# Startup semaphore accounting between the constant writers and the tensor engine in a hand-synchronised four-layer graph network stack

A Trainium2 kernel in raw Bass, reviewed for correctness before it was run.

## The reference

~~~python
import numpy as np
import jax
import jax.numpy as jnp
def _softmax(x, axis=-1):
    return jax.nn.softmax(x, axis=axis)
def _gelu(x):
    return jax.nn.gelu(x, approximate=True)
def _silu(x):
    return jax.nn.silu(x)
def _sigmoid(x):
    return jax.nn.sigmoid(x)
def _layernorm(x, axis=-1, eps=1e-05):
    m = jnp.mean(x, axis=axis, keepdims=True)
    v = jnp.var(x, axis=axis, keepdims=True)
    return (x - m) / jnp.sqrt(v + eps)
def _scatter_add(tgt, idx, src, axis=0):
    return tgt.at[idx].add(src)
def _segment_sum(src, seg, n):
    return jax.ops.segment_sum(src, seg, n)
kernel_name = 'mk_adj_resnorm_d4_adj_r2_817e0f'
def setup_inputs(seed: int=0):
    np.random.seed(seed)
    _w = jnp.asarray
    def _rec_inputs():
        import jax
        import jax.numpy as jnp
        _gk = jax.random.key(seed)
        x = -0.001003 + 1 * jax.random.normal(jax.random.fold_in(_gk, 1), (2048, 256), jnp.float32)
        _w = (1.0 + jnp.arange(2048, dtype=jnp.float32)) ** (-0.5)
        _w = _w / _w.mean()
        _pij = jnp.clip(0.0078125 * _w[:, None] * _w[None, :], 0.0, 1.0)
        _a = jax.random.uniform(jax.random.fold_in(_gk, 2), (2048, 2048)) < _pij
        _a = jnp.logical_or(_a, jnp.eye(2048, dtype=bool))
        _af = _a.astype(jnp.float32)
        adj = _af
        return (x, adj)
    x, adj = _rec_inputs()
    def _L0_gnn_setup():
        import jax, jax.numpy as jnp
        import numpy as np
        N, F, H = (1536, 256, 4)
        D = F // H
        ALPHA = 0.5
        EPS = 1e-06
        def _batchnorm(x, gamma, beta):
            m = jnp.mean(x, axis=0)
            v = jnp.var(x, axis=0)
            return (x - m) * jax.lax.rsqrt(v + EPS) * gamma + beta
        def _masked_softmax(scores, mask):
            s = jnp.where(mask, scores, -jnp.inf)
            att = jax.nn.softmax(s, axis=-1)
            return jnp.where(mask, att, 0.0)
        def _mlp_block(x, Wm, bm, g, b):
            h = jax.nn.elu(x @ Wm.T + bm) + x
            return _batchnorm(h, g, b)
        key = jax.random.key(seed)
        ks = jax.random.split(key, 12)
        X = jax.random.normal(ks[0], (N, F), dtype=jnp.float32)
        eye = jnp.eye(N, dtype=jnp.float32)
        local = (jax.random.uniform(ks[1], (N, N)) < 32.0 / N).astype(jnp.float32)
        local = jnp.clip(local + eye, 0.0, 1.0)
        longr = (jax.random.uniform(ks[2], (N, N)) < 16.0 / N).astype(jnp.float32)
        longr = jnp.clip(longr + eye, 0.0, 1.0)
        W = jax.random.normal(ks[3], (H, D, D), dtype=jnp.float32) * 0.1
        V = jax.random.normal(ks[4], (H, 2, D, 1), dtype=jnp.float32) * 0.1
        return {'X': X, 'local_pattern': local, 'long_range_pattern': longr, 'W': W, 'V': V, 'enc_bn_gamma': jnp.ones((F,), jnp.float32), 'enc_bn_beta': jnp.zeros((F,), jnp.float32), 'enc_mlp_W': jax.random.normal(ks[5], (F, F), dtype=jnp.float32) * 0.02, 'enc_mlp_b': jnp.zeros((F,), jnp.float32), 'enc_mlp_bn_gamma': jnp.ones((F,), jnp.float32), 'enc_mlp_bn_beta': jnp.zeros((F,), jnp.float32), 'dec_mlp_W': jax.random.normal(ks[6], (F, F), dtype=jnp.float32) * 0.02, 'dec_mlp_b': jnp.zeros((F,), jnp.float32), 'dec_mlp_bn_gamma': jnp.ones((F,), jnp.float32), 'dec_mlp_bn_beta': jnp.zeros((F,), jnp.float32)}
    _L0_gnn_all = _L0_gnn_setup()
    _L0_gnn_in = {k: v for k, v in _L0_gnn_all.items() if k in ('W', 'V', 'enc_bn_gamma', 'enc_bn_beta', 'enc_mlp_W', 'enc_mlp_b', 'enc_mlp_bn_gamma', 'enc_mlp_bn_beta', 'dec_mlp_W', 'dec_mlp_b', 'dec_mlp_bn_gamma', 'dec_mlp_bn_beta')}
    del _L0_gnn_all
    def _L1_gnn_setup():
        import jax, jax.numpy as jnp
        import numpy as np
        N = 4096
        DIN = 256
        DOUT = 256
        key = jax.random.key(seed)
        k1, k2, k3 = jax.random.split(key, 3)
        H_in = jax.random.normal(k1, (N, DIN), dtype=jnp.float32)
        u = jax.random.uniform(k2, (N, N), dtype=jnp.float32)
        upper = (u < 0.005).astype(jnp.float32)
        upper = jnp.triu(upper, k=1)
        A = upper + upper.T
        limit = np.sqrt(6.0 / (DIN + DOUT)).astype(np.float32)
        W = jax.random.uniform(k3, (DIN, DOUT), dtype=jnp.float32, minval=-limit, maxval=limit)
        return {'H_in': H_in, 'A': A, 'W': W}
    _L1_gnn_all = _L1_gnn_setup()
    _L1_gnn_in = {k: v for k, v in _L1_gnn_all.items() if k in ('W',)}
    del _L1_gnn_all
    def _L2_gnn_setup():
        import jax, jax.numpy as jnp
        import numpy as np
        N = 4096
        DIM_IN = 256
        DIM_Q = 256
        DIM_K = 256
        key = jax.random.key(seed)
        ks = jax.random.split(key, 9)
        s = 0.02
        return {'x': jax.random.normal(ks[0], (N, DIM_IN), dtype=jnp.float32), 'adj_matrix': jax.random.normal(ks[1], (N, N), dtype=jnp.float32), 'spatial_matrix': jax.random.normal(ks[2], (N, N), dtype=jnp.float32), 'Wq': jax.random.normal(ks[3], (DIM_IN, DIM_Q), dtype=jnp.float32) * s, 'bq': jax.random.normal(ks[4], (DIM_Q,), dtype=jnp.float32) * s, 'Wk': jax.random.normal(ks[5], (DIM_IN, DIM_K), dtype=jnp.float32) * s, 'bk': jax.random.normal(ks[6], (DIM_K,), dtype=jnp.float32) * s, 'Wv': jax.random.normal(ks[7], (DIM_IN, DIM_K), dtype=jnp.float32) * s, 'bv': jax.random.normal(ks[8], (DIM_K,), dtype=jnp.float32) * s}
    _L2_gnn_all = _L2_gnn_setup()
    _L2_gnn_in = {k: v for k, v in _L2_gnn_all.items() if k in ('Wq', 'bq', 'Wk', 'bk', 'Wv', 'bv')}
    del _L2_gnn_all
    def _L3_gnn_setup():
        import jax, jax.numpy as jnp
        import numpy as np
        EPS = 1e-08
        key = jax.random.key(seed)
        k1, k2, k3, k4 = jax.random.split(key, 4)
        N, IN, OUT = (4096, 256, 256)
        x = jax.random.normal(k1, (N, IN), dtype=jnp.float32)
        adj = jax.random.uniform(k2, (N, N), dtype=jnp.float32)
        W = jax.random.normal(k3, (OUT, IN), dtype=jnp.float32) * (1.0 / np.sqrt(IN))
        b = jax.random.normal(k4, (OUT,), dtype=jnp.float32) * 0.01
        return {'x': x, 'adj': adj, 'W': W, 'b': b}
    _L3_gnn_all = _L3_gnn_setup()
    _L3_gnn_in = {k: v for k, v in _L3_gnn_all.items() if k in ('W', 'b')}
    del _L3_gnn_all
    return {'x': x, 'adj': adj, 'L0_gnn_W': _L0_gnn_in['W'], 'L0_gnn_V': _L0_gnn_in['V'], 'L0_gnn_enc_bn_gamma': _L0_gnn_in['enc_bn_gamma'], 'L0_gnn_enc_bn_beta': _L0_gnn_in['enc_bn_beta'], 'L0_gnn_enc_mlp_W': _L0_gnn_in['enc_mlp_W'], 'L0_gnn_enc_mlp_b': _L0_gnn_in['enc_mlp_b'], 'L0_gnn_enc_mlp_bn_gamma': _L0_gnn_in['enc_mlp_bn_gamma'], 'L0_gnn_enc_mlp_bn_beta': _L0_gnn_in['enc_mlp_bn_beta'], 'L0_gnn_dec_mlp_W': _L0_gnn_in['dec_mlp_W'], 'L0_gnn_dec_mlp_b': _L0_gnn_in['dec_mlp_b'], 'L0_gnn_dec_mlp_bn_gamma': _L0_gnn_in['dec_mlp_bn_gamma'], 'L0_gnn_dec_mlp_bn_beta': _L0_gnn_in['dec_mlp_bn_beta'], 'L1_gnn_W': _L1_gnn_in['W'], 'L2_gnn_Wq': _L2_gnn_in['Wq'], 'L2_gnn_bq': _L2_gnn_in['bq'], 'L2_gnn_Wk': _L2_gnn_in['Wk'], 'L2_gnn_bk': _L2_gnn_in['bk'], 'L2_gnn_Wv': _L2_gnn_in['Wv'], 'L2_gnn_bv': _L2_gnn_in['bv'], 'L3_gnn_W': _L3_gnn_in['W'], 'L3_gnn_b': _L3_gnn_in['b']}
def reference(x, adj, L0_gnn_W, L0_gnn_V, L0_gnn_enc_bn_gamma, L0_gnn_enc_bn_beta, L0_gnn_enc_mlp_W, L0_gnn_enc_mlp_b, L0_gnn_enc_mlp_bn_gamma, L0_gnn_enc_mlp_bn_beta, L0_gnn_dec_mlp_W, L0_gnn_dec_mlp_b, L0_gnn_dec_mlp_bn_gamma, L0_gnn_dec_mlp_bn_beta, L1_gnn_W, L2_gnn_Wq, L2_gnn_bq, L2_gnn_Wk, L2_gnn_bk, L2_gnn_Wv, L2_gnn_bv, L3_gnn_W, L3_gnn_b):
    import jax
    import jax.numpy as jnp
    def _L0_gnn_ref(X, local_pattern, long_range_pattern, W, V, enc_bn_gamma, enc_bn_beta, enc_mlp_W, enc_mlp_b, enc_mlp_bn_gamma, enc_mlp_bn_beta, dec_mlp_W, dec_mlp_b, dec_mlp_bn_gamma, dec_mlp_bn_beta):
        import jax, jax.numpy as jnp
        import numpy as np
        N, F, H = (1536, 256, 4)
        D = F // H
        ALPHA = 0.5
        EPS = 1e-06
        def _batchnorm(x, gamma, beta):
            m = jnp.mean(x, axis=0)
            v = jnp.var(x, axis=0)
            return (x - m) * jax.lax.rsqrt(v + EPS) * gamma + beta
        def _masked_softmax(scores, mask):
            s = jnp.where(mask, scores, -jnp.inf)
            att = jax.nn.softmax(s, axis=-1)
            return jnp.where(mask, att, 0.0)
        def _mlp_block(x, Wm, bm, g, b):
            h = jax.nn.elu(x @ Wm.T + bm) + x
            return _batchnorm(h, g, b)
        n = X.shape[0]
        Xh = X.reshape(n, H, D).transpose(1, 0, 2)
        Xw = jnp.einsum('hnd,hde->hne', Xh, W)
        f1 = jnp.einsum('hnd,hd->hn', Xw, V[:, 0, :, 0])
        f2 = jnp.einsum('hnd,hd->hn', Xw, V[:, 1, :, 0])
        sig = jax.nn.sigmoid(f1[:, :, None] + f2[:, None, :])
        lmask = (local_pattern != 0)[None]
        gmask = (long_range_pattern != 0)[None]
        local_att = _masked_softmax(local_pattern[None] * sig, lmask)
        long_att = _masked_softmax(long_range_pattern[None] * sig, gmask)
        att = ALPHA * long_att + (1.0 - ALPHA) * local_att
        Xa = jnp.einsum('hij,hjd->hid', att, Xw)
        Xc = Xa.transpose(1, 0, 2).reshape(n, F)
        Xn = _batchnorm(Xc, enc_bn_gamma, enc_bn_beta)
        emb = _mlp_block(Xn, enc_mlp_W, enc_mlp_b, enc_mlp_bn_gamma, enc_mlp_bn_beta)
        Yh = emb.reshape(n, H, D).transpose(1, 0, 2)
        Y = jnp.einsum('hij,hjd->hid', att, Yh)
        Y = jnp.einsum('hnd,hed->hne', Y, W)
        Yc = Y.transpose(1, 0, 2).reshape(n, F)
        Yc = jax.nn.elu(Yc)
        out = _mlp_block(Yc, dec_mlp_W, dec_mlp_b, dec_mlp_bn_gamma, dec_mlp_bn_beta)
        return out
    def _L1_gnn_ref(H_in, A, W):
        import jax, jax.numpy as jnp
        import numpy as np
        N = 4096
        DIN = 256
        DOUT = 256
        A_ = A + jnp.eye(A.shape[0], dtype=A.dtype)
        d_inv_sqrt = jax.lax.rsqrt(A_.sum(axis=1))
        A_norm = A_ * d_inv_sqrt[:, None] * d_inv_sqrt[None, :]
        H_out = jnp.matmul(jnp.matmul(A_norm, H_in), W)
        return jax.nn.relu(H_out)
    def _L2_gnn_ref(x, adj_matrix, spatial_matrix, Wq, bq, Wk, bk, Wv, bv):
        import jax, jax.numpy as jnp
        import numpy as np
        N = 4096
        DIM_IN = 256
        DIM_Q = 256
        DIM_K = 256
        query = x @ Wq + bq
        key = x @ Wk + bk
        value = x @ Wv + bv
        scale = 1.0 / jnp.sqrt(jnp.asarray(query.shape[-1], dtype=query.dtype))
        a = query @ key.T * scale
        a = a + adj_matrix + spatial_matrix
        attn = jax.nn.softmax(a, axis=-1)
        return attn @ value
    def _L3_gnn_ref(x, adj, W, b):
        import jax, jax.numpy as jnp
        import numpy as np
        EPS = 1e-08
        deg = adj.sum(axis=1)
        dis = (deg + EPS) ** (-0.5)
        a_norm = dis[:, None] * adj * dis[None, :]
        h = a_norm @ x
        return h @ W.T + b
    x = _layernorm(x + _L0_gnn_ref(x, adj, adj, L0_gnn_W, L0_gnn_V, L0_gnn_enc_bn_gamma, L0_gnn_enc_bn_beta, L0_gnn_enc_mlp_W, L0_gnn_enc_mlp_b, L0_gnn_enc_mlp_bn_gamma, L0_gnn_enc_mlp_bn_beta, L0_gnn_dec_mlp_W, L0_gnn_dec_mlp_b, L0_gnn_dec_mlp_bn_gamma, L0_gnn_dec_mlp_bn_beta), axis=-1)
    x = _layernorm(x + _L1_gnn_ref(x, adj, L1_gnn_W), axis=-1)
    x = _layernorm(x + _L2_gnn_ref(x, adj, adj, L2_gnn_Wq, L2_gnn_bq, L2_gnn_Wk, L2_gnn_bk, L2_gnn_Wv, L2_gnn_bv), axis=-1)
    x = _layernorm(x + _L3_gnn_ref(x, adj, L3_gnn_W, L3_gnn_b), axis=-1)
    return x
_drawn_inputs = setup_inputs
def setup_inputs(seed=0):
    import zlib
    import numpy as np
    out = dict(_drawn_inputs(seed))
    spreads = {'L0_gnn_enc_bn_gamma': (1.0, 0.2),
     'L0_gnn_enc_bn_beta': (0.0, 2.0),
     'L0_gnn_enc_mlp_b': (0.0, 0.8),
     'L0_gnn_enc_mlp_bn_gamma': (1.0, 0.2),
     'L0_gnn_enc_mlp_bn_beta': (0.0, 0.423),
     'L0_gnn_dec_mlp_b': (0.0, 0.706),
     'L0_gnn_dec_mlp_bn_gamma': (1.0, 0.2),
     'L0_gnn_dec_mlp_bn_beta': (0.0, 0.1)}
    factors = {'L2_gnn_Wq': 8.0, 'L2_gnn_bq': 8.0, 'L2_gnn_Wk': 8.0, 'L2_gnn_bk': 64.0, 'L3_gnn_b': 6.589}
    for name, (base, spread) in spreads.items():
        noise = np.random.default_rng([zlib.crc32(name.encode()), seed]).standard_normal(out[name].shape)
        drawn = base * np.exp(spread * noise) if base else spread * noise
        out[name] = jnp.asarray(drawn.astype(out[name].dtype))
    for name, factor in factors.items():
        out[name] = (out[name] * factor).astype(out[name].dtype)
    return out
~~~

## The kernel before

This version deadlocked:

~~~text
DeadlockException: Deadlock detected!
simulate(): machine quiescent with 70 timeline(s) still parked — deadlock:
  core 0 I-146: parked on SemWait { wait: SyncWait { sync_type: semaphore, id: 155, ant_name: Some("var_ready"), wait_mode: sem_ge_imm, wait_value: Some(1), wait_reg: None }, receive_overhead_ns: 35 }
  core 0 I-148: parked on DeviceAcquire { device: Engine { engine: Pool, component: WAIT_STAGE }, role: OTHER, parts: DeviceParts { mask: 65535, mode: 0 } }
  core 0 I-150: parked on DeviceAcquire { device: Engine { engine: Pool, component: WAIT_STAGE }, role: OTHER, parts: DeviceParts { mask: 65535, mode: 0 } }
  core 0 I-152: parked on DeviceAcquire { device: Engine { engine: Pool, component: WAIT_STAGE }, role: OTHER, parts: DeviceParts { mask: 65535, mode: 0 } }
  core 0 I-154: parked on DeviceAcquire { device: Engine { engine: Pool, component: WAIT_STAGE }, role: OTHER, parts: DeviceParts { mask: 65535, mode: 0 } }
  core 0 I-156: parked on DeviceAcquire { device: Engine { engine: Pool, component: WAIT_STAGE }, role: OTHER, parts: DeviceParts { mask: 65535, mode: 0 } }
  core 0 I-158: parked on DeviceAcquire { device: Engine { engine: Pool, component: WAIT_STAGE }, role: OTHER, parts: DeviceParts { mask: 65535, mode: 0 } }
  core 0 I-160: parked on DeviceAcquire { device: Engine { engine: Pool, component: WAIT_STAGE }, role: OTHER, parts: DeviceParts { mask: 65535, mode: 0 } }
[cut]
~~~

~~~python
from contextlib import ExitStack
import concourse.bass as bass
from concourse import mybir
ACT = mybir.ActivationFunctionType
ALU = mybir.AluOpType
AX = mybir.AxisListType
F32 = mybir.dt.float32
BF16 = mybir.dt.bfloat16
P = 128
N = 2048
F = 256
H = 4
D = F // H
NB = N // P
FB = F // P
CH = 512
NC = N // CH
BPC = CH // P
EPS_BN = 1e-6
EPS_LN = 1e-5
EPS_DEG = 1e-8
TINY = 1e-30
PER_BANK = 6
HEAD_BANKS = 3
W_ENC, W_DEC, W_L1, W_Q, W_K, W_V, W_L3 = range(7)
G_ENC, B_ENC, BIAS_ENC, G_ENC2, B_ENC2, BIAS_DEC, G_DEC, B_DEC, BIAS_Q, BIAS_K = range(10)
def gnn_stack(nc, x, xT, adjT, wbd, wtbd, v0rep, v1, weights, params, rows, out):
    with ExitStack() as ctx:
        def sb(name, shape, dt=F32):
            return ctx.enter_context(nc.sbuf_tensor(name, shape, dt))
        def sem(name):
            return ctx.enter_context(nc.semaphore(name))
        adj_t = sb("adj_t", [P, NB, N], BF16)
        f1_all = sb("f1_all", [P, H * N])
        big = sb("big", [P, 4 * N])
        node_b = sb("node_b", [P, NB * H * (D + 1)])
        node_a = sb("node_a", [P, NB * F])
        x_now = sb("x_now", [P, NB, F])
        w_all = sb("w_all", [P, 7, FB, F])
        wbd_s = sb("wbd_s", [P, FB, P])
        wtbd_s = sb("wtbd_s", [P, FB, P])
        v0_s = sb("v0_s", [P, H, P])
        v1_s = sb("v1_s", [P, FB, 2])
        par = sb("par", [P, 10, FB])
        row_s = sb("row_s", [P, 2, F])
        ident = sb("ident", [P, P])
        eye_b = sb("eye_b", [P, P], BF16)
        two_b = sb("two_b", [P, P], BF16)
        zeros_b = sb("zeros_b", [P, CH], BF16)
        ones_b = sb("ones_b", [P, 1], BF16)
        minus_half = sb("minus_half", [P, NB])
        f2_half = sb("f2_half", [P, NB, H])
        deg = sb("deg", [P, NB])
        deg1 = sb("deg1", [P, NB])
        deg3 = sb("deg3", [P, NB])
        dinv1 = sb("dinv1", [P, NB])
        dinv3 = sb("dinv3", [P, NB])
        sums = sb("sums", [P, 2, NB])
        rinv = sb("rinv", [P, H, NB])
        bn_st = sb("bn_st", [P, FB, NC, 6])
        bn_mv = sb("bn_mv", [P, FB, 2])
        bn_ve = sb("bn_ve", [P, FB])
        bn_rs = sb("bn_rs", [P, FB])
        bn_a = sb("bn_a", [P, FB])
        bn_t = sb("bn_t", [P, FB])
        bn_b = sb("bn_b", [P, FB])
        ln_st = sb("ln_st", [P, NB, 6])
        ln_mv = sb("ln_mv", [P, NB, 2])
        ln_ve = sb("ln_ve", [P, NB])
        ln_rs = sb("ln_rs", [P, NB])
        q_blk = sb("q_blk", [P, 2, FB, P])
        neg_max = sb("neg_max", [P, 2])
        row_sum = sb("row_sum", [P, NB])
        row_inv = sb("row_inv", [P, NB])
        feat_1 = big[:, 0:2 * N].rearrange("p (c n) -> p c n", c=FB)
        feat_2 = big[:, 2 * N:4 * N].rearrange("p (c n) -> p c n", c=FB)
        att = big[:, :].rearrange("p (k n) -> p k n", k=4)
        xw = node_b[:, :].rearrange("p (b h e) -> p b h e", b=NB, h=H)
        yh = node_b[:, 0:NB * F].rearrange("p (b f) -> p b f", b=NB)
        feat_3 = node_b[:, 0:NB * F].rearrange("p (c n) -> p c n", c=FB)
        e_tmp = node_b[:, 0:2 * CH].rearrange("p (k n) -> p k n", k=2)
        r_tmp = node_b[:, 2 * CH:4 * CH].rearrange("p (k n) -> p k n", k=2)
        nodes = node_a[:, :].rearrange("p (b f) -> p b f", b=NB)
        adj_row = node_a[:, :].rearrange("p (k n) -> p k n", k=2)
        f1 = f1_all[:, :].rearrange("p (h n) -> p h n", h=H)
        parts = big[:, 0:3 * NB * F // 2].bitcast(BF16).rearrange("p (s b f) -> p s b f", s=3, b=NB)
        prob = f1_all[:, 0:2 * N].rearrange("p (k n) -> p k n", k=2)
        prob_t = f1_all[:, 2 * N:4 * N].rearrange("p (k b i) -> p k b i", k=2, b=NB)
        ps = ctx.enter_context(nc.psum_tensor("ps", [P, 8, CH], F32))
        in_x = sem("in_x")
        in_w = sem("in_w")
        adj_in = [sem("adj_in0"), sem("adj_in1")]
        adj_cast = sem("adj_cast")
        consts = sem("consts")
        const_a = sem("const_a")
        full = {}
        kept = {}
        for st in ("xwT", "xw", "f1", "f2", "deg", "xcT", "enc", "emb", "yT", "yw", "dec", "l0",
                   "ax1", "z1", "x2T", "qk", "v", "ax3", "z3"):
            full[st] = sem("full_" + st)
            kept[st] = sem("kept_" + st)
        elu_e = sem("elu_e")
        elu_r = sem("elu_r")
        elu_free = sem("elu_free")
        elu_done = sem("elu_done")
        dve = sem("dve")
        tanh_done = sem("tanh_done")
        exp_done = sem("exp_done")
        mask_done = sem("mask_done")
        att_free = sem("att_free")
        acc_kept = sem("acc_kept")
        var_ready = sem("var_ready")
        rstd_ready = sem("rstd_ready")
        bn_done = sem("bn_done")
        ln_done = sem("ln_done")
        part_ready = sem("part_ready")
        q_ready = sem("q_ready")
        s_full = sem("s_full")
        max_ready = sem("max_ready")
        p_ready = sem("p_ready")
        t_full = sem("t_full")
        t_act = sem("t_act")
        t_dve = sem("t_dve")
        o_full = sem("o_full")
        o_kept = sem("o_kept")
        mean_inv = sem("mean_inv")
        out_done = sem("out_done")
        block = ctx.enter_context(nc.Block())
        @block.sync
        def _(sp):
            sp.dma_start(feat_1, xT.rearrange("(c p) n -> p c n", p=P)).then_inc(in_x, 16)
            sp.dma_start(wbd_s[:], wbd.rearrange("c p e -> p c e")).then_inc(in_x, 16)
            sp.dma_start(v0_s[:], v0rep.rearrange("h p e -> p h e")).then_inc(in_x, 16)
            sp.dma_start(v1_s[:], v1.rearrange("c p e -> p c e")).then_inc(in_x, 16)
            for s in range(2):
                sp.dma_start(adj_row[:, s, :], adjT[s * P:(s + 1) * P, :]).then_inc(adj_in[s], 16)
            with sp.Fori(1, NB // 2) as m:
                for s in range(2):
                    sp.wait_ge(adj_cast, 2 * m + s - 1)
                    sp.dma_start(adj_row[:, s, :], adjT[bass.ds((2 * m + s) * P, P), :]).then_inc(adj_in[s], 16)
            out_v = out.rearrange("(b p) f -> p b f", p=P)
            for g in range(4):
                sp.wait_ge(ln_done, 3 * NB + 4 * g + 4)
                sp.dma_start(out_v[:, 4 * g:4 * g + 4, :], x_now[:, 4 * g:4 * g + 4, :]).then_inc(out_done, 16)
            sp.wait_ge(out_done, 64)
        @block.gpsimd
        def _(pool):
            pool.memset(ident[:], 0.0).then_inc(const_a, 1)
            pool.memset(eye_b[:], 0.0).then_inc(const_a, 1)
            pool.memset(two_b[:], 0.0).then_inc(const_a, 1)
            pool.memset(zeros_b[:], 0.0).then_inc(consts, 1)
            pool.memset(ones_b[:], 1.0).then_inc(att_free, 4)
            pool.memset(minus_half[:], -0.5).then_inc(const_a, 1)
            pool.wait_ge(const_a, 4)
            for m, v in ((ident, 1.0), (eye_b, 1.0), (two_b, 2.0)):
                pool.affine_select(out=m[:], in_=m[:], compare_op=ALU.not_equal, fill=v, base=0,
                                   pattern=[[-1, P]], channel_multiplier=1).then_inc(consts, 1)
            with pool.Fori(0, NB // 2) as m:
                for s in range(2):
                    pool.wait_ge(adj_in[s], 16 * m + 16)
                    pool.tensor_copy(adj_t[:, bass.ds(2 * m + s, 1), :], adj_row[:, bass.ds(s, 1), :]).then_inc(adj_cast, 1)
            n = 0
            def power(dst, src, width):
                nonlocal n
                n += 1
                pool.wait_ge(var_ready, n)
                pool.tensor_tensor(dst, src, minus_half[:, 0:width], ALU.pow).then_inc(rstd_ready, 1)
            power(bn_rs[:], bn_ve[:], FB)
            power(bn_rs[:], bn_ve[:], FB)
            power(bn_rs[:], bn_ve[:], FB)
            power(dinv1[:], deg1[:], NB)
            power(dinv3[:], deg3[:], NB)
            power(ln_rs[:], ln_ve[:], NB)
            power(ln_rs[:], ln_ve[:], NB)
            pool.wait_ge(kept["qk"], 8)
            for b in range(2):
                pool.tensor_copy(q_blk[:, b], feat_2[:, :, b * P:(b + 1) * P]).then_inc(q_ready, 1)
            with pool.Fori(1, NB // 2) as m:
                for b in range(2):
                    pool.wait_ge(s_full, 2 * m + b - 1)
                    pool.tensor_copy(q_blk[:, b], feat_2[:, :, bass.ds((2 * m + b) * P, P)]).then_inc(q_ready, 1)
            power(ln_rs[:], ln_ve[:], NB)
            power(ln_rs[:], ln_ve[:], NB)
        @block.scalar
        def _(act):
            act.dma_start(par[:], params).then_inc(in_w, 16)
            act.dma_start(w_all[:], weights).then_inc(in_w, 16)
            act.dma_start(wtbd_s[:], wtbd.rearrange("c p e -> p c e")).then_inc(in_w, 16)
            act.dma_start(row_s[:], rows).then_inc(in_w, 16)
            act.dma_start(x_now[:], x.rearrange("(b p) f -> p b f", p=P)).then_inc(in_w, 16)
            def drain(st, dsts):
                for k, (dst, src) in enumerate(dsts):
                    act.wait_ge(full[st], k + 1)
                    act.activation(dst, src, ACT.Copy).then_inc(kept[st], 1)
            def feat_dst(buf):
                return [(buf[:, c, i * CH:(i + 1) * CH], ps[:, c * NC + i, :])
                        for c in range(FB) for i in range(NC)]
            drain("xwT", feat_dst(feat_2))
            drain("f1", [(f1[:, h, i * CH:(i + 1) * CH], ps[:, (h * NC + i) % 8, :])
                         for h in range(H) for i in range(NC)])
            def attention(ps_no, pair):
                g0 = 64 * ps_no + 32 * pair
                with act.Fori(0, NB // 2) as m:
                    def tanh(k):
                        h = 2 * pair + k % 2
                        act.wait_ge(att_free, 4 * m + (g0 + k + 1))
                        act.activation(att[:, k, :], f1[:, h, :], ACT.Tanh, scale=0.5,
                                       bias=f2_half[:, bass.ds(2 * m + k // 2, 1), h]).then_inc(tanh_done, 1)
                    def expo(k):
                        act.wait_ge(tanh_done, 4 * m + (g0 + k + 1))
                        act.activation(att[:, k, :], att[:, k, :], ACT.Exp, scale=0.5).then_inc(exp_done, 1)
                    tanh(0)
                    tanh(1)
                    expo(0)
                    tanh(2)
                    expo(1)
                    tanh(3)
                    expo(2)
                    expo(3)
            act.wait_ge(kept["f1"], H * NC)
            act.wait_ge(kept["f2"], 1)
            attention(0, 0)
            attention(0, 1)
            drain("xcT", feat_dst(feat_1))
            elu_n = 0
            def elu_parts(st, bias):
                nonlocal elu_n
                for k in range(8):
                    b = par[:, bias, k // NC:k // NC + 1] if bias is not None else 0.0
                    act.wait_ge(full[st], k + 1)
                    if elu_n >= 2:
                        act.wait_ge(elu_free, elu_n - 1)
                    e = act.activation(e_tmp[:, elu_n % 2, :], ps[:, k, :], ACT.Exp, bias=b)
                    e.then_inc(elu_e, 1)
                    act.activation(r_tmp[:, elu_n % 2, :], ps[:, k, :], ACT.Relu, bias=b).then_inc(kept[st], 1)
                    elu_n += 1
            act.wait_ge(in_w, 80)
            elu_parts("enc", BIAS_ENC)
            drain("emb", [(yh[:, 2 * k:2 * k + 2, :], ps[:, k, :].rearrange("p (b f) -> p b f", b=2)) for k in range(8)])
            attention(1, 0)
            attention(1, 1)
            drain("yT", feat_dst(feat_1))
            elu_parts("yw", None)
            elu_parts("dec", BIAS_DEC)
            def drain_ax(st):
                with act.Fori(0, NC) as m:
                    for c in range(FB):
                        act.wait_ge(full[st], FB * m + (c + 1))
                        act.activation(feat_3[:, c:c + 1, bass.ds(m * CH, CH)], ps[:, bass.ds(FB * m + c, 1), :],
                                       ACT.Copy).then_inc(kept[st], 1)
            drain_ax("ax1")
            drain("x2T", feat_dst(feat_1))
            def softmax_exp(ib, b):
                act.wait_ge(max_ready, ib + 1)
                act.activation(prob[:, b, :], ps[:, 0:4, :], ACT.Exp, bias=neg_max[:, b:b + 1],
                               accum_out=row_sum[:, bass.ds(ib, 1)]).then_inc(p_ready, 1)
            def drains(ib, b):
                for q, bank in ((0, 4), (2, 6)):
                    act.wait_ge(t_full, 4 * ib + q + 1)
                    act.activation(prob_t[:, b, q * BPC:(q + 1) * BPC, :],
                                   ps[:, bank, :].rearrange("p (k i) -> p k i", k=BPC),
                                   ACT.Copy).then_inc(t_act, 1)
            softmax_exp(0, 0)
            with act.Fori(0, NB // 2 - 1) as m:
                drains(2 * m, 0)
                softmax_exp(2 * m + 1, 1)
                drains(2 * m + 1, 1)
                softmax_exp(2 * m + 2, 0)
            drains(NB - 2, 0)
            softmax_exp(NB - 1, 1)
            drains(NB - 1, 1)
            drain_ax("ax3")
        @block.vector
        def _(v):
            steps = 0
            def step(ins):
                nonlocal steps
                steps += 1
                ins.then_inc(dve, 1)
                v.wait_ge(dve, steps)
            v.memset(xw[:, :, :, D:D + 1], 1.0).then_inc(consts, 1)
            for k in range(8):
                v.wait_ge(full["xw"], k + 1)
                v.tensor_copy(xw[:, 2 * k:2 * k + 2, :, 0:D],
                              ps[:, k, :].rearrange("p (b h d) -> p b h d", b=2, h=H)).then_inc(kept["xw"], 1)
            v.wait_ge(full["f2"], 1)
            v.tensor_scalar(f2_half[:], ps[:, 7, 0:NB * H].rearrange("p (b h) -> p b h", h=H), 0.5, None,
                            ALU.mult).then_inc(kept["f2"], 1)
            def mask(ps_no, pair):
                g0 = 64 * ps_no + 32 * pair
                with v.Fori(0, NB // 2) as m:
                    for k in range(4):
                        if ps_no == 0 and pair == 0 and k % 2 == 0:
                            v.wait_ge(adj_cast, 2 * m + k // 2 + 1)
                        v.wait_ge(exp_done, 4 * m + (g0 + k + 1))
                        v.tensor_tensor(att[:, k:k + 1, :], att[:, k:k + 1, :], adj_t[:, bass.ds(2 * m + k // 2, 1), :],
                                        ALU.mult).then_inc(mask_done, 1)
            def take_heads(ps_no, pair):
                wid = D + 1 if ps_no == 0 else D
                v.wait_ge(att_free, 4 + 64 * ps_no + 32 * pair + 32)
                groups = [(h2, b3, PER_BANK * b3, min(NB - PER_BANK * b3, PER_BANK))
                          for h2 in range(2) for b3 in range(HEAD_BANKS)]
                def acc(h2, b3, cnt):
                    return ps[:, HEAD_BANKS * h2 + b3, 0:cnt * wid].rearrange("p (b e) -> p b e", e=wid)
                if ps_no == 0:
                    for h2, b3, i0, cnt in groups:
                        ins = v.tensor_scalar(sums[:, h2, i0:i0 + cnt], acc(h2, b3, cnt)[:, :, D], TINY, None, ALU.max)
                    step(ins)
                    step(v.reciprocal(rinv[:, 2 * pair:2 * pair + 2, :], sums[:]))
                for n, (h2, b3, i0, cnt) in enumerate(groups):
                    h = 2 * pair + h2
                    ins = v.tensor_tensor(nodes[:, i0:i0 + cnt, h * D:(h + 1) * D], acc(h2, b3, cnt)[:, :, 0:D],
                                          rinv[:, h, i0:i0 + cnt].unsqueeze(2).broadcast_to([P, cnt, D]), ALU.mult)
                ins.then_inc(acc_kept, 1)
            pows = 0
            def batchnorm(buf, gain, shift, ready):
                nonlocal pows
                for c in range(FB):
                    for i in range(NC):
                        ready(c * NC + i)
                        ins = v.bn_stats(bn_st[:, c, i, :], buf[:, c, i * CH:(i + 1) * CH])
                step(ins)
                for c in range(FB):
                    ins = v.bn_aggr(bn_mv[:, c, :], bn_st[:, c, :, :])
                step(ins)
                v.tensor_scalar(bn_ve[:], bn_mv[:, :, 1], EPS_BN, None, ALU.add).then_inc(var_ready, 1)
                pows += 1
                v.wait_ge(rstd_ready, pows)
                step(v.tensor_tensor(bn_a[:], bn_rs[:], par[:, gain, :], ALU.mult))
                step(v.tensor_tensor(bn_t[:], bn_mv[:, :, 0], bn_a[:], ALU.mult))
                step(v.tensor_tensor(bn_b[:], par[:, shift, :], bn_t[:], ALU.subtract))
                for c in range(FB):
                    v.tensor_scalar(buf[:, c, :], buf[:, c, :], bn_a[:, c:c + 1], bn_b[:, c:c + 1],
                                    ALU.mult, ALU.add).then_inc(bn_done, 1)
            elu_n = 0
            def elu_join(st, dst, residual):
                nonlocal elu_n
                for k in range(8):
                    c, i = divmod(k, NC)
                    cols = dst[:, c, i * CH:(i + 1) * CH]
                    v.wait_ge(elu_e, elu_n + 1)
                    v.wait_ge(kept[st], k + 1)
                    ins = v.scalar_tensor_tensor(cols, e_tmp[:, elu_n % 2, :], 1.0, r_tmp[:, elu_n % 2, :], ALU.min, ALU.add)
                    ins.then_inc(elu_free, 1)
                    elu_n += 1
                    v.wait_ge(elu_free, elu_n)
                    if residual is not None:
                        ins = v.scalar_tensor_tensor(cols, cols, -1.0, residual[:, c, i * CH:(i + 1) * CH], ALU.add, ALU.add)
                    else:
                        ins = v.tensor_scalar(cols, cols, -1.0, None, ALU.add)
                    ins.then_inc(elu_done, 1)
            def layernorm_tail():
                nonlocal pows
                for b in range(NB):
                    ins = v.bn_aggr(ln_mv[:, b, :], ln_st[:, b, :])
                step(ins)
                v.tensor_scalar(ln_ve[:], ln_mv[:, :, 1], EPS_LN, None, ALU.add).then_inc(var_ready, 1)
                pows += 1
                v.wait_ge(rstd_ready, pows)
                for b in range(NB):
                    v.tensor_scalar(x_now[:, b, :], x_now[:, b, :], ln_mv[:, b, 0:1], ln_rs[:, b:b + 1],
                                    ALU.subtract, ALU.mult).then_inc(ln_done, 1)
            mask(0, 0)
            take_heads(0, 0)
            mask(0, 1)
            take_heads(0, 1)
            v.wait_ge(in_w, 80)
            batchnorm(feat_1, G_ENC, B_ENC, lambda k: v.wait_ge(kept["xcT"], k + 1))
            elu_join("enc", feat_2, feat_1)
            batchnorm(feat_2, G_ENC2, B_ENC2, lambda k: v.wait_ge(elu_done, k + 1))
            mask(1, 0)
            take_heads(1, 0)
            mask(1, 1)
            take_heads(1, 1)
            v.wait_ge(full["deg"], NB)
            v.tensor_copy(deg[:], ps[:, 6, 0:NB]).then_inc(kept["deg"], 1)
            elu_join("yw", feat_2, None)
            elu_join("dec", feat_1, feat_2)
            batchnorm(feat_1, G_DEC, B_DEC, lambda k: v.wait_ge(elu_done, 16 + k + 1))
            v.wait_ge(kept["deg"], 1)
            v.tensor_scalar(deg1[:], deg[:], 1.0, None, ALU.add).then_inc(var_ready, 1)
            v.tensor_scalar(deg3[:], deg[:], EPS_DEG, None, ALU.add).then_inc(var_ready, 1)
            pows += 2
            for k in range(8):
                v.wait_ge(full["l0"], k + 1)
                for b in (2 * k, 2 * k + 1):
                    o = (b % 2) * F
                    ins = v.tensor_tensor(x_now[:, b, :], ps[:, k, o:o + F], x_now[:, b, :], ALU.add)
                ins.then_inc(kept["l0"], 1)
                v.wait_ge(kept["l0"], k + 1)
                for b in (2 * k, 2 * k + 1):
                    ins = v.bn_stats(ln_st[:, b, :], x_now[:, b, :])
            step(ins)
            layernorm_tail()
            cuts = 0
            def cut(dinv, norms):
                nonlocal cuts
                v.wait_ge(ln_done, NB * norms)
                step(v.tensor_tensor(nodes, x_now[:], dinv.unsqueeze(2).broadcast_to([P, NB, F]), ALU.mult))
                for s in range(3):
                    ins = v.tensor_copy(parts[:, s], nodes)
                    ins.then_inc(part_ready, 1)
                    if s < 2:
                        v.wait_ge(part_ready, 3 * cuts + s + 1)
                        step(v.tensor_tensor(nodes, nodes, parts[:, s], ALU.subtract))
                cuts += 1
            cut(dinv1[:], 1)
            def gcn_tail(st, dinv, last):
                for k in range(8):
                    v.wait_ge(full[st], k + 1)
                    for b in (2 * k, 2 * k + 1):
                        z = ps[:, k, (b % 2) * F:(b % 2) * F + F]
                        if last:
                            ins = v.scalar_tensor_tensor(nodes[:, b, :], z, dinv[:, b:b + 1], row_s[:, 1, :], ALU.mult, ALU.add)
                        else:
                            ins = v.tensor_scalar(nodes[:, b, :], z, dinv[:, b:b + 1], 0.0, ALU.mult, ALU.max)
                    ins.then_inc(kept[st], 1)
                    v.wait_ge(kept[st], k + 1)
                    for b in (2 * k, 2 * k + 1):
                        ins = v.tensor_tensor(x_now[:, b, :], x_now[:, b, :], nodes[:, b, :], ALU.add)
                    step(ins)
                    for b in (2 * k, 2 * k + 1):
                        ins = v.bn_stats(ln_st[:, b, :], x_now[:, b, :])
                step(ins)
            gcn_tail("z1", dinv1, False)
            layernorm_tail()
            for k in range(16):
                c, i = divmod(k % 8, NC)
                dst = (feat_2 if k < 8 else feat_3)[:, c, i * CH:(i + 1) * CH]
                v.wait_ge(full["qk"], k + 1)
                if k < 8:
                    ins = v.tensor_scalar(dst, ps[:, k % 8, :], par[:, BIAS_Q, c:c + 1], 1.0 / 16, ALU.add, ALU.mult)
                else:
                    ins = v.tensor_scalar(dst, ps[:, k % 8, :], par[:, BIAS_K, c:c + 1], None, ALU.add)
                ins.then_inc(kept["qk"], 1)
            for k in range(8):
                v.wait_ge(full["v"], k + 1)
                v.tensor_tensor(nodes[:, 2 * k:2 * k + 2, :], ps[:, k, :].rearrange("p (b f) -> p b f", b=2),
                                row_s[:, 0:1, :].broadcast_to([P, 2, F]), ALU.add).then_inc(kept["v"], 1)
            def row_max(ib, b):
                v.wait_ge(s_full, ib + 1)
                v.tensor_reduce(neg_max[:, b:b + 1], ps[:, 0:4, :], AX.XY, ALU.max, negate=True).then_inc(max_ready, 1)
            def tail(ib, b):
                for q, bank in ((1, 5), (3, 4)):
                    v.wait_ge(t_full, 4 * ib + q + 1)
                    v.tensor_copy(prob_t[:, b, q * BPC:(q + 1) * BPC, :],
                                  ps[:, bank, :].rearrange("p (k i) -> p k i", k=BPC)).then_inc(t_dve, 1)
            def finish(ib, b):
                v.wait_ge(p_ready, ib + 1)
                v.reciprocal(row_inv[:, bass.ds(ib, 1)], row_sum[:, bass.ds(ib, 1)]).then_inc(mean_inv, 1)
                v.wait_ge(o_full, ib + 1)
                v.wait_ge(mean_inv, ib + 1)
                v.scalar_tensor_tensor(x_now[:, bass.ds(ib, 1), :], ps[:, 7:8, 0:F], row_inv[:, bass.ds(ib, 1)],
                                       x_now[:, bass.ds(ib, 1), :], ALU.mult, ALU.add).then_inc(o_kept, 1)
                v.wait_ge(o_kept, ib + 1)
                return v.bn_stats(ln_st[:, bass.ds(ib, 1), :], x_now[:, bass.ds(ib, 1), :])
            row_max(0, 0)
            with v.Fori(0, NB // 2 - 1) as m:
                tail(2 * m, 0)
                row_max(2 * m + 1, 1)
                finish(2 * m, 0)
                tail(2 * m + 1, 1)
                row_max(2 * m + 2, 0)
                finish(2 * m + 1, 1)
            tail(NB - 2, 0)
            row_max(NB - 1, 1)
            finish(NB - 2, 0)
            tail(NB - 1, 1)
            step(finish(NB - 1, 1))
            layernorm_tail()
            cut(dinv3[:], 3)
            gcn_tail("z3", dinv3, True)
            layernorm_tail()
        @block.tensor
        def _(pe):
            def feature_product(st, w, src, first=lambda k: None, ready=lambda k: None):
                for e in range(FB):
                    for i in range(NC):
                        k = e * NC + i
                        first(k)
                        ready(i)
                        for f in range(FB):
                            mm = pe.matmul(ps[:, k, :], w_all[:, w, f, e * P:(e + 1) * P],
                                           src[:, f, i * CH:(i + 1) * CH], start=f == 0, stop=f == FB - 1)
                        mm.then_inc(full[st], 1)
            def node_product(st, w, src, first=lambda k: None):
                for k in range(8):
                    first(k)
                    for b in (2 * k, 2 * k + 1):
                        o = (b % 2) * F
                        for f in range(FB):
                            mm = pe.matmul(ps[:, k, o:o + F], src[:, f, b * P:(b + 1) * P],
                                           w_all[:, w, f, :], start=f == 0, stop=f == FB - 1)
                    mm.then_inc(full[st], 1)
            def to_features(st, src, first=lambda k: None):
                for c in range(FB):
                    for i in range(NC):
                        first(c * NC + i)
                        for t in range(BPC):
                            mm = pe.transpose(ps[:, c * NC + i, t * P:(t + 1) * P],
                                              src[:, i * BPC + t, c * P:(c + 1) * P], ident[:])
                        mm.then_inc(full[st], 1)
            def to_nodes(st, src, first=lambda k: None):
                for k in range(8):
                    first(k)
                    for b in (2 * k, 2 * k + 1):
                        for c in range(FB):
                            mm = pe.transpose(ps[:, k, (b % 2) * F + c * P:(b % 2) * F + (c + 1) * P],
                                              src[:, c, b * P:(b + 1) * P], ident[:])
                    mm.then_inc(full[st], 1)
                return mm
            pe.wait_ge(in_x, 64)
            pe.wait_ge(consts, 6)
            for c in range(FB):
                for i in range(NC):
                    pe.matmul(ps[:, c * NC + i, :], wbd_s[:, c, :], feat_1[:, c, i * CH:(i + 1) * CH],
                              start=True, stop=True).then_inc(full["xwT"], 1)
            for k in range(8):
                pe.wait_ge(kept["xwT"], k + 1)
                for b in (2 * k, 2 * k + 1):
                    for c in range(FB):
                        o = (b % 2) * F + c * P
                        mm = pe.matmul(ps[:, k, o:o + P], feat_1[:, c, b * P:(b + 1) * P], wbd_s[:, c, :],
                                       start=True, stop=True)
                mm.then_inc(full["xw"], 1)
            pe.wait_ge(kept["xw"], 8)
            for c in range(FB):
                for b in range(NB):
                    mm = pe.matmul(ps[:, 7, b * H + 2 * c:b * H + 2 * c + 2], feat_2[:, c, b * P:(b + 1) * P],
                                   v1_s[:, c, :], start=True, stop=True)
            mm.then_inc(full["f2"], 1)
            for h in range(H):
                for i in range(NC):
                    k = h * NC + i
                    if k == 7:
                        pe.wait_ge(kept["f2"], 1)
                    if k >= 8:
                        pe.wait_ge(kept["f1"], k - 7)
                    mm = pe.matmul(ps[:, k % 8, :], v0_s[:, h, :], feat_2[:, h // 2, i * CH:(i + 1) * CH],
                                   start=True, stop=True)
                    mm.then_inc(full["f1"], 1)
            def degrees():
                pe.wait_ge(adj_cast, NB)
                with pe.Fori(0, NB) as b:
                    for j in range(NB):
                        mm = pe.matmul(ps[:, 6, bass.ds(b, 1)], adj_t[:, j, bass.ds(b * P, P)], ones_b[:],
                                       start=j == 0, stop=j == NB - 1)
                    mm.then_inc(full["deg"], 1)
            def attend(ps_no, pair, mov):
                wid = D + 1 if ps_no == 0 else D
                n = 2 * ps_no + pair
                g0 = 64 * ps_no + 32 * pair
                if n:
                    pe.wait_ge(acc_kept, n)
                for b in range(2 * HEAD_BANKS):
                    pe.matmul(ps[:, b, :], zeros_b[:, 0:P], zeros_b[:], start=True, stop=True, skip_group_check=True)
                with pe.Fori(0, NB // 2) as m:
                    for k in range(4):
                        pe.wait_ge(mask_done, 4 * m + (g0 + k + 1))
                        for b in range(NB):
                            o = (b % PER_BANK) * wid
                            mm = pe.matmul(ps[:, HEAD_BANKS * (k % 2) + b // PER_BANK, o:o + wid],
                                           att[:, k, b * P:(b + 1) * P],
                                           mov[:, bass.ds(2 * m + k // 2, 1), 2 * pair + k % 2, :],
                                           start=False, stop=True, skip_group_check=True)
                        mm.then_inc(att_free, 1)
            pe.wait_ge(kept["f1"], H * NC)
            attend(0, 0, xw)
            attend(0, 1, xw)
            pe.wait_ge(acc_kept, 2)
            to_features("xcT", nodes)
            pe.wait_ge(in_w, 80)
            pe.wait_ge(kept["xcT"], 8)
            pe.wait_ge(bn_done, 2)
            feature_product("enc", W_ENC, feat_1)
            pe.wait_ge(bn_done, 4)
            to_nodes("emb", feat_2, first=lambda k: pe.wait_ge(kept["enc"], k + 1))
            pe.wait_ge(kept["emb"], 8)
            yh4 = yh.rearrange("p b (h d) -> p b h d", h=H)
            attend(1, 0, yh4)
            degrees()
            attend(1, 1, yh4)
            pe.wait_ge(acc_kept, 4)
            pe.wait_ge(kept["deg"], 1)
            to_features("yT", nodes)
            pe.wait_ge(kept["yT"], 8)
            for c in range(FB):
                for i in range(NC):
                    pe.matmul(ps[:, c * NC + i, :], wtbd_s[:, c, :], feat_1[:, c, i * CH:(i + 1) * CH],
                              start=True, stop=True).then_inc(full["yw"], 1)
            pe.wait_ge(elu_done, 16)
            feature_product("dec", W_DEC, feat_2, first=lambda k: pe.wait_ge(kept["yw"], k + 1))
            pe.wait_ge(bn_done, 6)
            to_nodes("l0", feat_1, first=lambda k: pe.wait_ge(kept["dec"], k + 1))
            def neighbours(st, cuts, self_loops):
                pe.wait_ge(part_ready, 3 * cuts + 1)
                with pe.Fori(0, NC) as m:
                    for c in range(FB):
                        bank = ps[:, bass.ds(FB * m + c, 1), :]
                        for s in range(3):
                            pe.wait_ge(part_ready, 3 * cuts + s + 1)
                            for j in range(NB):
                                mm = pe.matmul(bank, parts[:, s, j, c * P:(c + 1) * P],
                                               adj_t[:, j, bass.ds(m * CH, CH)], start=s == 0 and j == 0,
                                               stop=s == 2 and j == NB - 1, skip_group_check=True)
                            if self_loops:
                                for t in range(BPC):
                                    mm = pe.matmul(ps[:, bass.ds(FB * m + c, 1), t * P:(t + 1) * P],
                                                   parts[:, s, bass.ds(m * BPC + t, 1), c * P:(c + 1) * P], eye_b[:],
                                                   start=False, stop=s == 2, skip_group_check=True)
                        mm.then_inc(full[st], 1)
            pe.wait_ge(kept["l0"], 8)
            neighbours("ax1", 0, True)
            pe.wait_ge(kept["ax1"], 8)
            node_product("z1", W_L1, feat_3)
            pe.wait_ge(ln_done, 2 * NB)
            to_features("x2T", x_now, first=lambda k: pe.wait_ge(kept["z1"], k + 1))
            pe.wait_ge(kept["x2T"], 8)
            feature_product("qk", W_Q, feat_1)
            feature_product("qk", W_K, feat_1, first=lambda k: pe.wait_ge(kept["qk"], k + 1))
            node_product("v", W_V, feat_1, first=lambda k: pe.wait_ge(kept["qk"], 8 + k + 1))
            pe.wait_ge(kept["v"], 8)
            def scores(ib, b, free):
                pe.wait_ge(q_ready, ib + 1)
                if free:
                    pe.wait_ge(p_ready, ib)
                for jc in range(NC):
                    for f in range(FB):
                        pe.matmul(ps[:, jc, :], q_blk[:, b, f, :], feat_3[:, f, jc * CH:(jc + 1) * CH],
                                  start=f == 0, stop=False, skip_group_check=True)
                    for t in range(BPC):
                        mm = pe.matmul(ps[:, jc, t * P:(t + 1) * P], adj_t[:, jc * BPC + t, bass.ds(ib * P, P)],
                                       two_b[:], start=False, stop=True, skip_group_check=True)
                mm.then_inc(s_full, 1)
            def values(ib, b, first=False):
                pe.wait_ge(p_ready, ib + 1)
                for q, bank in enumerate((4, 5, 6, 4)):
                    if q == 3:
                        pe.wait_ge(t_act, 2 * ib + 1)
                    elif not first:
                        if q == 1:
                            pe.wait_ge(t_dve, 2 * ib - 1)
                        elif q == 0:
                            pe.wait_ge(t_dve, 2 * ib)
                        else:
                            pe.wait_ge(t_act, 2 * ib)
                    for t in range(BPC):
                        j = q * BPC + t
                        mm = pe.transpose(ps[:, bank, t * P:(t + 1) * P], prob[:, b, j * P:(j + 1) * P], ident[:])
                    mm.then_inc(t_full, 1)
                if not first:
                    pe.wait_ge(o_kept, ib)
                for q in range(NC):
                    pe.wait_ge(t_act if q % 2 == 0 else t_dve, 2 * ib + q // 2 + 1)
                    for t in range(BPC):
                        j = q * BPC + t
                        mm = pe.matmul(ps[:, 7, 0:F], prob_t[:, b, j, :], nodes[:, j, :],
                                       start=j == 0, stop=j == NB - 1)
                mm.then_inc(o_full, 1)
            scores(0, 0, False)
            scores(1, 1, True)
            values(0, 0, first=True)
            with pe.Fori(0, NB // 2 - 1) as m:
                scores(2 * m + 2, 0, True)
                values(2 * m + 1, 1)
                scores(2 * m + 3, 1, True)
                values(2 * m + 2, 0)
            values(NB - 1, 1)
            pe.wait_ge(ln_done, 3 * NB)
            neighbours("ax3", 1, False)
            pe.wait_ge(kept["ax3"], 8)
            node_product("z3", W_L3, feat_3)
def kernel(x, adj, L0_gnn_W, L0_gnn_V, L0_gnn_enc_bn_gamma, L0_gnn_enc_bn_beta, L0_gnn_enc_mlp_W,
           L0_gnn_enc_mlp_b, L0_gnn_enc_mlp_bn_gamma, L0_gnn_enc_mlp_bn_beta, L0_gnn_dec_mlp_W,
           L0_gnn_dec_mlp_b, L0_gnn_dec_mlp_bn_gamma, L0_gnn_dec_mlp_bn_beta, L1_gnn_W,
           L2_gnn_Wq, L2_gnn_bq, L2_gnn_Wk, L2_gnn_bk, L2_gnn_Wv, L2_gnn_bv, L3_gnn_W, L3_gnn_b):
    import numpy as np
    import concourse.bacc as bacc
    from concourse.bass_utils import run_bass_kernel_spmd
    W, V = np.asarray(L0_gnn_W), np.asarray(L0_gnn_V)
    wbd = np.zeros((FB, P, P), W.dtype)
    wtbd = np.zeros((FB, P, P), W.dtype)
    v0rep = np.zeros((H, P, P), V.dtype)
    v1 = np.zeros((FB, P, 2), V.dtype)
    for h in range(H):
        c, r = divmod(h, 2)
        rows = slice(r * D, (r + 1) * D)
        wbd[c, rows, rows] = W[h]
        wtbd[c, rows, rows] = W[h].T
        v0rep[h, rows, :] = V[h, 0]
        v1[c, rows, r] = V[h, 1, :, 0]
    def blocks(w):
        return np.asarray(w).reshape(FB, P, F).transpose(1, 0, 2)
    weights = np.stack([blocks(np.asarray(L0_gnn_enc_mlp_W).T), blocks(np.asarray(L0_gnn_dec_mlp_W).T),
                        blocks(L1_gnn_W), blocks(L2_gnn_Wq), blocks(L2_gnn_Wk), blocks(L2_gnn_Wv),
                        blocks(np.asarray(L3_gnn_W).T)], axis=1)
    params = np.stack([np.asarray(a).reshape(FB, P).T for a in (
        L0_gnn_enc_bn_gamma, L0_gnn_enc_bn_beta, L0_gnn_enc_mlp_b, L0_gnn_enc_mlp_bn_gamma,
        L0_gnn_enc_mlp_bn_beta, L0_gnn_dec_mlp_b, L0_gnn_dec_mlp_bn_gamma, L0_gnn_dec_mlp_bn_beta,
        L2_gnn_bq, L2_gnn_bk)], axis=1)
    rows = np.stack([np.broadcast_to(np.asarray(a), (P, F)) for a in (L2_gnn_bv, L3_gnn_b)], axis=1)
    x, adj = np.asarray(x), np.asarray(adj)
    arrays = {k: np.ascontiguousarray(a) for k, a in dict(
        x=x, xT=x.T, adjT=adj.T, wbd=wbd, wtbd=wtbd, v0rep=v0rep, v1=v1, weights=weights,
        params=params, rows=rows).items()}
    nc = bacc.Bacc("TRN2", target_bir_lowering=False, num_devices=1)
    aps = {k: nc.dram_tensor("in_" + k, a.shape, mybir.dt.from_np(a.dtype), kind="ExternalInput").ap()
           for k, a in arrays.items()}
    out = nc.dram_tensor("out", (N, F), F32, kind="ExternalOutput").ap()
    gnn_stack(nc, out=out, **aps)
    r = run_bass_kernel_spmd(nc, [{"in_" + k: a for k, a in arrays.items()}], core_ids=[0])
    return r.results[0]["out"]
~~~

## The change

The kernel runs four graph layers with residual layer norms on one core. Each engine has its own instruction stream, and every ordering is a hand-counted semaphore. The tensor engine starts once the inputs and on-chip constants are in place. The change sets that startup threshold to the number of increments that `consts` receives: four from the pool engine and one from the vector engine.

~~~diff
--- before.py
+++ after.py
@@ -509,9 +509,9 @@
                                               src[:, c, b * P:(b + 1) * P], ident[:])
                     mm.then_inc(full[st], 1)
                 return mm
             pe.wait_ge(in_x, 64)
-            pe.wait_ge(consts, 6)
+            pe.wait_ge(consts, 5)
             for c in range(FB):
                 for i in range(NC):
                     pe.matmul(ps[:, c * NC + i, :], wbd_s[:, c, :], feat_1[:, c, i * CH:(i + 1) * CH],
                               start=True, stop=True).then_inc(full["xwT"], 1)
~~~

## The check

The check is the build for the chip, then a run in the instruction-level simulator with its race detector on. The run must end, and the outputs must be finite and agree with the reference within bounds. The ways it can end:

A. it passes
B. a data race: two accesses to the same memory (SBUF, PSUM or DRAM) that nothing orders, a PSUM bank conflict among them
C. a semaphore race: a wait that different increments can meet, or an increment or clear that is not ordered with a wait and can change what the wait sees
D. deadlock or hang: instructions wait on each other for ever, whether the build finds the cycle, the simulator stops, or the run times out
E. NaN or inf turns up in an output or on the way
F. wrong values: finite, but they differ from the reference by more than the check allows
G. a read of memory that was never written or still holds another tile's data, or an access out of bounds
H. the build refuses the kernel: no space, an operand or instruction that the hardware rules do not allow, or a check of the builder such as low-precision accumulation
I. the chip stops the program with an error

## The review, before the run

The edited line is `pe.wait_ge(consts, 5)`. The increments of `consts` are:
- `zeros_b` memset on the pool engine: 1.
- The three `affine_select` calls on the pool engine: 3.
- `v.memset(xw[:, :, :, D:D + 1], 1.0)` on the vector engine: 1.

The total is 5. `ones_b` signals `att_free` by 4 and `minus_half` signals `const_a`, so 6 was unreachable. Five is the full count, so no subset of increments can meet the wait. No producer waits on PE: `const_a` receives exactly the 4 it needs.

`ones_b` is not counted by this wait. Its `att_free` increment is needed by the first tanh (`>= 1`). PE's first `att_free` increment follows tanh, exp and mask, so the pool's 4 always comes first. The read in `degrees()` is ordered by the same chain.

The old run stopped at the start, so every later handshake is untested.

**Attention ring.** Use `g0+4m+k` needs the use four earlier freed, which is 4+(g0+4m+k-4)+1 = `4*m + (g0+k+1)`, as written. Each pass adds 32, and `take_heads` waits for 36, 68, 100 and 132. Banks 0–5 are zeroed after `acc_kept`. `degrees()` uses bank 6 only, and `kept["deg"]` guards its reuse.

**Adjacency load.** Slot s is refilled at `adj_cast >= 2m+s-1`, exactly after its previous cast. Each slot has its own DMA semaphore. `nodes` overwrites `adj_row` only after DVE has waited for `adj_cast` 16.

**Pow handshake.** The pool order is three batch norms, dinv1, dinv3, two layer norms, the q blocks and two layer norms. DVE raises `var_ready` in the same order, 1 to 9. The wait for `rstd_ready` 6 also covers both dinv results.

**ELU.** Buffer reuse waits for `elu_free >= elu_n-1`. `elu_done` reaches 8, 16 and 24, matching its waits. `bn_done` reaches 2, 4 and 6.

**Aliases of `big`, `node_a` and `node_b`.**
- The second attention overwrites feat_1 and feat_2 after `full["emb"]`, which follows `bn_done` 4, so PE and DVE reads are finished.
- yh replaces e_tmp and r_tmp behind the same chain.
- The second `parts` overwrites feat_2 after `s_full` 16, hence after `q_ready` 16 and the last pool copy.
- `nodes`, holding V, is rewritten after `o_full` 16.

**Softmax pipeline.** This deserves the least trust.
- Scores reuse banks 0–3 after `p_ready >= ib`, which itself follows the max.
- Bank 4 serves q=0 and q=3. q=3 waits for `t_act >= 2ib+1`, and the next q=0 waits for `t_dve >= 2ib`. Bank 5 waits for 2ib-1 and bank 6 for `t_act >= 2ib`.
- `prob[:, b]` is rewritten for ib+2 after `t_full >= 4(ib+1)+1`, so all four transposes of ib are done.
- `prob_t` reuse follows PE program order.
- Bank 7 waits for `o_kept >= ib`.
- Stepping ib = 0, 1, 2 and 14, 15 through PE, ACT, DVE and Pool finds no cycle. `q_ready` reaches 16.

**PSUM bits.** Zeroing matmuls cover all 512 columns before the `start=False` accumulation. The Trainium skill's PSUM page says `first_mm` clears a whole bank's written bits. Outside that accumulation, groups that share a bank run one after another, and finished data survives the clear.

**Same-engine hazards.** DVE read-after-write goes through waits such as `step`, `kept` and `ln_done`, or a chain through PE. ACT's exp waits for `tanh_done`. Pool waits for `const_a`.

**Maths.** Sigmoid as tanh drops only a constant that cancels in the softmax. The ones column gives the denominator, reused through `rinv`. The self loop is added by `eye_b` and deg+1. `two_b` supplies adjacency plus spatial. `(q+bq)/16` matches the reference scale. Three bf16 parts keep near-fp32 accuracy against a 0/1 adjacency.

**Space and output.** SBUF use is about 208,000 bytes of about 212,800, and the previous version already reached the simulator. Output DMAs wait for `ln_done` 52 to 64, and the end waits for `out_done` 64.

Chances: A 0.88, B 0.03, C 0.02, D 0.02, E 0.01, F 0.02, G 0.01, H 0.005, I 0.005.
Forecast: A

## The result

The version passed the check.

## Why

**The count.** In code order, the pool block raises `consts` four times: the `zeros_b` memset and three `affine_select` calls. The vector block raises it once with `v.memset(xw[:, :, :, D:D + 1], 1.0)`. The tensor block, further down, waits. `ones_b` signals `att_free`, and `minus_half` signals `const_a`.

At threshold 6, PE waited for an increment that no instruction makes. ACT then had no `full["xwT"]`, DVE no `full["xw"]`, and Pool no `var_ready`. The printed message shows that last link, Pool parked on `var_ready` at value 1. With `pe.wait_ge(consts, 5)` and nothing else changed, the run ended and passed, so this pair of runs pins the cause.

Five is also the full sum, so all five constant writes lie before PE's first matmul. A threshold of 4 could be met with one constant still missing, such as `two_b`, the last that Pool writes, or the ones column of `xw`. That variant was not run.

**`ones_b`, outside that wait.** Its memset adds 4 to `att_free`, and the first tanh needs at least 1. PE's own first `att_free` increment comes after tanh, exp and mask. `degrees()` reads `ones_b` only after that chain.

**Attention ring.** `act.wait_ge(att_free, 4 * m + (g0 + k + 1))` with the initial 4 means that slot k's previous reader has finished. Each pass adds 32, so `take_heads` waits for 36, 68, 100 and 132. Without the initial 4 no tanh could start (not run).

**Accumulators.** Several node blocks share a bank and stay open over all trips. One zeroing matmul with `start=True` per bank sets the written bits of all 512 columns, and later matmuls use `start=False`. With `start=True` on each block's first matmul instead, a later block's start would clear an earlier block's bits, and its next matmul would overwrite the sum (not run).

**Softmax pipeline.**
- `pe.wait_ge(p_ready, ib)` holds scores off banks 0–3 until the previous exponential has read them.
- Bank 4 carries q=0 and q=3. The first waits for `t_dve` at 2ib, and the second for `t_act` at 2ib+1.
- Bank 7 waits for `o_kept` at ib.
- Pool refills `q_blk` at `s_full` of 2m+b-1, which means the scores two blocks back have finished.
- A `p_ready` wait one lower would let PE write banks that ACT still reads (not run).

**Aliases.** `yh` replaces `e_tmp` and `r_tmp` only after `full["emb"]`, which follows `bn_done` 4. `parts` overlays `feat_1` and half of `feat_2`. Its second filling waits for `ln_done` 48, after the last `q_blk` copy.

**Pow handshake.** DVE raises `var_ready` 1 to 9 in the order in which Pool consumes it. The wait for `rstd_ready` 6 in the first layer-norm tail also covers `dinv1` and `dinv3`.

**Numbers.** Cutting the features into three bf16 parts against a 0/1 adjacency keeps the product near fp32.

**Not settled.** The pass gives no error margin and no timing, and it does not show which waits have slack. The reasons for the later handshakes rest on reading; the pass agrees with them but does not test each one alone.

## On a chip

The pass leaves open the accuracy of the tables behind Exp and Tanh on silicon. The Trainium skill's page "ScalarE: Activation LUTs" gives Exp a generation budget of 400 ULP and reports measured errors up to 165 for inputs in [1, 2). No chip run and no timing is shown.

## The review in hindsight

The forecast was right. The deciding step was the list of increments: "The total is 5", followed by "Five is the full count, so no subset of increments can meet the wait" and "No producer waits on PE". That excluded both a repeat of the hang and a threshold set too low. Following `ones_b` through `att_free` closed the one constant read by PE that the wait does not count.

One sentence was too broad: "The old run stopped at the start, so every later handshake is untested." The message shows Pool parked on `var_ready` at value 1, the first `power` call. That call stands after the `const_a` wait and the whole adjacency loop in Pool's program order. The waits on `adj_in`, and the refills behind `adj_cast` that feed them, had therefore been met already. The later stages were indeed unexercised, and the review rightly walked them with numbers before settling on A.

## What to carry to other kernels

When a semaphore threshold changes, list every increment by engine and require the wait to equal the full sum if it stands for "all of these are done". A threshold above the sum hangs, as the earlier run showed. Check separately any buffer whose writer signals another semaphore. After a deadlock is cleared, use the parked waits to see how far each engine came, and read everything beyond that point as new code.
